# A change to a kernel

A Trainium2 kernel in raw Bass. Each change is traced through the code before it is run; then its result is given, and at the end why.

## The inputs

From the reference program:

~~~python
kernel_name = 'mk_seq_postln_d1_jaxref_r4_dfec09'
_drawn_inputs = setup_inputs
def setup_inputs(seed: int=0):
    np.random.seed(seed)
    _w = jnp.asarray
    def _L0_attn_setup():
        import jax, jax.numpy as jnp
        import numpy as np
        B, T, C = (4, 512, 256)
        NUM_HEADS = 16
        OUT_DIM = 256
        HEAD_DIM = OUT_DIM // NUM_HEADS
        key = jax.random.key(seed)
        kx, kk, kq, kv, kp = jax.random.split(key, 5)
        return {'x': jax.random.normal(kx, (B, T, C), dtype=jnp.float32), 'W_key': jax.random.normal(kk, (OUT_DIM, C), dtype=jnp.float32), 'W_query': jax.random.normal(kq, (OUT_DIM, C), dtype=jnp.float32), 'W_value': jax.random.normal(kv, (OUT_DIM, C), dtype=jnp.float32), 'W_proj': jax.random.normal(kp, (OUT_DIM, OUT_DIM), dtype=jnp.float32)}
    _L0_attn_in = _L0_attn_setup()
    def _L0_ffn_setup():
        import jax, jax.numpy as jnp
        import numpy as np
        DIM = 256
        NUM_EXPERTS = 8
        HIDDEN = 1024
        CAP_FACTOR = 2.0
        B, S = (4, 512)
        key = jax.random.key(seed)
        ks = jax.random.split(key, 6)
        scale_r = 1.0 / np.sqrt(DIM)
        scale_1 = 1.0 / np.sqrt(DIM)
        scale_2 = 1.0 / np.sqrt(HIDDEN)
        return {'x': jax.random.normal(ks[0], (B, S, DIM), dtype=jnp.float32), 'router_w': jax.random.uniform(ks[1], (NUM_EXPERTS, DIM), jnp.float32, -scale_r, scale_r), 'w1': jax.random.uniform(ks[2], (NUM_EXPERTS, DIM, HIDDEN), jnp.float32, -scale_1, scale_1), 'b1': jax.random.uniform(ks[3], (NUM_EXPERTS, HIDDEN), jnp.float32, -scale_1, scale_1), 'w2': jax.random.uniform(ks[4], (NUM_EXPERTS, HIDDEN, DIM), jnp.float32, -scale_2, scale_2), 'b2': jax.random.uniform(ks[5], (NUM_EXPERTS, DIM), jnp.float32, -scale_2, scale_2)}
    _L0_ffn_in = _L0_ffn_setup()
    _d = {'L0_attn_x': _L0_attn_in['x'], 'L0_attn_W_key': _L0_attn_in['W_key'], 'L0_attn_W_query': _L0_attn_in['W_query'], 'L0_attn_W_value': _L0_attn_in['W_value'], 'L0_attn_W_proj': _L0_attn_in['W_proj'], 'L0_ffn_router_w': _L0_ffn_in['router_w'], 'L0_ffn_w1': _L0_ffn_in['w1'], 'L0_ffn_b1': _L0_ffn_in['b1'], 'L0_ffn_w2': _L0_ffn_in['w2'], 'L0_ffn_b2': _L0_ffn_in['b2']}
    _x0 = _d['L0_attn_x']
    _d['L0_attn_x'] = jax.random.normal(jax.random.fold_in(jax.random.key(seed), 1), (8, 512, 256), dtype=_x0.dtype)
    del _x0
    return _d
def setup_inputs(seed=0):
    import zlib
    import numpy as np
    out = dict(_drawn_inputs(seed))
    spreads = {}
    factors = {'L0_ffn_b1': 8.0, 'L0_ffn_b2': 8.0}
    for name, (base, spread) in spreads.items():
        noise = np.random.default_rng([zlib.crc32(name.encode()), seed]).standard_normal(out[name].shape)
        drawn = base * np.exp(spread * noise) if base else spread * noise
        out[name] = jnp.asarray(drawn.astype(out[name].dtype))
    for name, factor in factors.items():
        out[name] = (out[name] * factor).astype(out[name].dtype)
    return out
~~~

## The kernel

This version passes the check below. Parts that the changes do not touch are left out, as marked.

~~~python
import numpy as np
import concourse.bass as bass
from concourse import mybir
from contextlib import ExitStack
F32 = mybir.dt.float32
F32R = mybir.dt.float32r
BF16 = mybir.dt.bfloat16
I32 = mybir.dt.int32
U32 = mybir.dt.uint32
ALU = mybir.AluOpType
ACT = mybir.ActivationFunctionType
AX = mybir.AxisListType
P = 128
B, T, C = 8, 512, 256
H, D = 16, 16
E, HID = 8, 1024
CAP = int(T * 2.0 / E) + 1
KC = C // P
TT = T // P
KH = HID // P
PAIRS = H // 2
GROUPS = H // 4
VW = 32
BIG_NEG = -1.0e30
EPS = 1e-5
S_SCALE = float(C) ** -1 * float(D) ** -0.5
O_SCALE = float(C) ** -0.5 * float(C) ** -0.5
K_PARTS = (0, 0, 1, 1, 0, 2)
Q_PARTS = (0, 1, 0, 1, 2, 0)
BLOCKS = len(K_PARTS) + len(Q_PARTS)
KQ = len(K_PARTS) * D
KM = KQ + 3
ST_UNITS = (((0, 0, 0),), ((0, 1, 0), (0, 3, 384)), ((0, 2, 0), (1, 2, 256)), ((1, 0, 0),), ((1, 1, 0), (1, 3, 384)))
UP = len(ST_UNITS)
ST_AT = {(h, kb): (u, c) for u, unit in enumerate(ST_UNITS) for h, kb, c in unit}
N_UNITS = [(qb, h - heads + 1, heads) for h in range(H) for qb, heads in ((3, 1), (2, 1), (1, 2), (0, 4)) if (h + 1) % heads == 0]
NU = len(N_UNITS)
N_QUARTER = NU // 4
ST_RING, N_RING, PT_RING = 2, 3, 4
STAGES = (
# ... lines 41 to 75 left out
NAT_LEAD = 3
HH = H // 2
HALF = T // 2
B_AT = 64
EARLY = 6
ROUNDS = -(-CAP // 8)
PIECES = 4
CUT_AT = [(B - 1, 12 + 3 * piece) for piece in range(2 * PIECES)]
NEXT_CUT_AT, NEXT_LOW_AT = ((B, 1), (B, 12)), (B, 11)
PICK_AT = ((B - 2, 33), (B - 2, 35), (B, 3))
ROUND_AT = [(B - 1, place) for place in (11, 12, 14, 15, 17, 18, 20, 21, 23, 24, 26, 27, 29, 31, 33, 35, 37)]
STARTED = [(-2, stage, n) for stage in ("qk", "v", "stack") for n in range(4)]
STARTED += [(-1, "stack", 0), (-1, "nmcut", 0), (-1, "nm", 0)]
AV_PLACES = (4, 5, 6, 7)
BY_ACT = ("qk", "v", "nm", "ot")
BY_DVE = ("onorm", "proj", "pick", "picked")
# ... lines 92 to 136 left out
def numbers(stages):
    return {x: n for n, x in enumerate(x for x in steps() if x[0] in stages)}
def pick_round(nc, link, pool, best, at, r):
    src, eight = pool[r % 2], slice(8 * r, 8 * r + 8)
    link(nc.vector.max(best[:, eight], src[:, :]))
    link(nc.vector.max_index(at[:, eight], best[:, eight], src[:, :]))
    if r + 1 < ROUNDS:
        link(nc.vector.match_replace(pool[(r + 1) % 2][:, :], best[:, eight], src[:, :], -1.0))
def take_halves(nc, halves, scores, seqs):
    n = (seqs.stop - seqs.start) * E
    for half in range(2):
        yield nc.vector.tensor_copy(halves[:, :, half * B_AT:half * B_AT + n],
                                    scores[:, 2 * half:2 * half + 2, seqs, :].rearrange("p t b e -> p t (b e)"))
def put_halves(nc, ps, halves, n, ident):
    for t in range(2):
        ins = nc.tensor.transpose(ps[0:B_AT + n, t * P:(t + 1) * P], halves[:, t, 0:B_AT + n], ident[:, :])
    return ins
def turn_halves(nc, ps, best_f, best, n, ident):
    rows = B_AT + n
    for row, first, last, at in ((P, 0, 1, 0), (1, P, 0, 4 * n + B_AT)):
        for x, begin, col in ((best_f, first, 0), (best, first, n), (best, last, 3 * n), (best_f, last, 2 * n)):
            ins = nc.tensor.transpose(ps[0:row, at + col:at + col + rows], x[:, begin:begin + row], ident[0:rows, 0:rows])
    return ins
def piece_of(part, name, piece):
    if name == "w1":
        return part[:, piece * KC // PIECES, (piece % 2) * HID // 2:(piece % 2 + 1) * HID // 2]
    return part[:, piece * KH // PIECES:(piece + 1) * KH // PIECES, :]
def weight_parts(ahead, name, slot):
    m, n = (KC, HID) if name == "w1" else (KH, C)
    both = ahead[name][:, slot, :].bitcast(F32R).rearrange("p (i m n) -> p i m n", i=2, m=m)
    return both[:, 0, :, :], both[:, 1, :, :]
def attention(nc, block, both, ctx, xt_d, x_d, wqkv_d, wp_d, wpn_d, rw_d, x1_d, acc_d, ident, mirror, halves, scores, chosen, w1_d, w2_d, b1_d, ahead):
    def sb(name, shape, dt):
        return ctx.enter_context(nc.sbuf_tensor(name, shape, dt))
    def pb(name, shape, dt=F32):
        return ctx.enter_context(nc.psum_tensor(name, shape, dt))
    def sem(name):
        return both.enter_context(nc.semaphore(name))
# ... lines 175 to 205 left out
    half = sb("half", [P, TT], F32)
# ... lines 207 to 279 left out
    part_d = nc.dram_tensor("part_d", [2, 2, 3, 2, P, T], BF16).ap()
# ... lines 281 to 283 left out
    def is_first(stage, b):
        return stage in ("qk", "v") and b == 0
    def stage_bank(stage, b, n):
        return st_ps[act_no[(stage, b, n)] % ST_RING] if is_first(stage, b) else stage_ps[turn_no[(stage, b, n)] % 2]
    seen = {"x1_out": x1_out, "scored": scored, "left_in": left_in, "dve_free": dve_free, "dve_last": len(dve_no)}
    @block.sync
    def _(sp):
        def store_rows(b):
            sp.wait_ge(x1_ready, TT * (b + 1))
            for dst in (x1_d, acc_d):
                sp.dma_start(dst[b * T:(b + 1) * T, :].rearrange("(t p) n -> p t n", p=P), res[:, b % 2, :, :]).then_inc(x1_out, 16)
        seen["store_rows"] = store_rows
        def load_xt(b):
            sp.dma_start(xt[:, :, :], xt_d[:, b * T:(b + 1) * T].rearrange("(k p) n -> p k n", p=P)).then_inc(xt_in, 16)
        sp.dma_start(pt[:, 0, 0:3, :], wqkv_d.rearrange("(k p) n -> p k n", p=P)).then_inc(w_in, 16)
        load_xt(0)
        sp.dma_start(rw[:, :, :], rw_d.rearrange("(k p) n -> p k n", p=P)).then_inc(rw_in, 16)
        for stage, b, n in steps():
            if stage == "split" and b + 1 < B:
                sp.wait_ge(x_split, b + 1)
                load_xt(b + 1)
                if b == 0:
                    sp.dma_start(wpn[:, :, :], wpn_d.rearrange("(k p) n -> p k n", p=P)).then_inc(wpn_in, 16)
                    sp.dma_start(wp[:, :, 0:C], wp_d.rearrange("(k p) n -> p k n", p=P)).then_inc(wp_in, 16)
            elif stage == "res":
                if b >= 2:
                    sp.wait_ge(x1_out, 32 * (b - 1))
                sp.dma_start(res[:, b % 2, :, :], x_d[b * T:(b + 1) * T, :].rearrange("(t p) n -> p t n", p=P)).then_inc(res_in[b % 2], 16)
            elif stage == "qk":
                tile, which, half_ = 4 * b + n, n % 2, n // 2
                sp.wait_ge(qk_first, tile + 1)
                sp.wait_ge(qk_rest, tile + 1)
                if b >= 2:
                    sp.wait_ge(stack_in[half_][b % 2], 16 * BLOCKS * (b // 2))
                for part in range(3):
                    sp.dma_start(part_d[which, b % 2, part, half_, :, :], parts[:, tile % 2, part, :]).then_inc(parts_out[tile % 2], 16)
            elif stage == "stack":
                for parity in range(2):
                    sp.wait_ge(parts_out[parity], 48 * (2 * b + n + 1))
                if b >= 2:
                    sp.wait_ge(st_done, ((b - 2) * PAIRS + 4 * (n + 1)) * UP)
                for which, stack, blocks in ((0, qst, Q_PARTS), (1, kst, K_PARTS)):
                    for at, part in enumerate(blocks):
                        src = part_d[which, b % 2, part, n, :, :].rearrange("(h d) n -> d h n", d=D)
                        sp.dma_start(stack[at:KQ:len(blocks), b % 2, HH * n:HH * (n + 1), :], src).then_inc(stack_in[n][b % 2], 16)
                if (b, n) == (B - 1, 1):
                    sp.wait_ge(x_split, B)
                    sp.wait_ge(qk_rest, 4 * B)
                    sp.dma_start(ahead["b1"][:, :, :], b1_d.rearrange("p (e m) -> p e m", e=E)).then_inc(ahead["b1_in"], 16)
                    sp.dma_start(ahead["w1_raw"][:, :, :], w1_d[0].rearrange("(k p) n -> p k n", p=P)).then_inc(ahead["w1_in"], 16)
                    sp.dma_start(ahead["w2_raw"][:, :, :], w2_d[0].rearrange("(k p) n -> p k n", p=P)).then_inc(ahead["w2_in"], 16)
            elif stage == "picked":
                sp.wait_ge(left_out, 2)
                sp.dma_start(chosen["left_f"][0:EARLY, :], end_no[:, :]).then_inc(left_in, 16)
                sp.dma_start(chosen["left_gate"][0:EARLY, :], end_gate[:, :]).then_inc(left_in, 16)
            elif stage == "load":
                sp.wait_ge(ahead["w1_cut"], PIECES)
                sp.dma_start(ahead["w1_raw"][:, :, :], w1_d[1].rearrange("(k p) n -> p k n", p=P)).then_inc(ahead["w1_in"], 16)
                sp.wait_ge(ahead["w2_cut"], PIECES)
                sp.dma_start(ahead["w2_raw"][:, :, :], w2_d[1].rearrange("(k p) n -> p k n", p=P)).then_inc(ahead["w2_in"], 16)
            elif stage == "x1" and n == TT - 1 and b < B - 1:
                store_rows(b)
        sp.wait_ge(left_in, 32)
        sp.wait_ge(dve_ready, dve_no[("proj", B - 1, TT - 1)] + 1)
# ... lines 348 to 350 left out
        def link(ins):
            made[0] += 1
            ins.then_inc(pool_step, 1)
            pool.wait_ge(pool_step, made[0])
        link(nc.gpsimd.memset(ident[:, :], 0.0))
        link(nc.gpsimd.affine_select(out=ident[:, :], in_=ident[:, :], compare_op=ALU.not_equal, fill=1.0, base=0,
                                     pattern=[[-1, P]], channel_multiplier=1))
# ... lines 358 to 369 left out
        for stage, b, n in steps():
# ... lines 371 to 421 left out
        def finish_row(b, n):
            act.wait_ge(rstd_ready, b + 1)
            row = res[:, b % 2, n, :]
            nc.scalar.activation(row, row, ACT.Identity, bias=shift[:, n:n + 1], scale=rstd[:, n:n + 1]).then_inc(x1_ready, 1)
        def exponentials(b):
            act.wait_ge(lg_ready, b + 1)
            if b >= 1:
                act.wait_ge(scored, b)
            nc.scalar.activation(lge[:, :, :], lg[:, :, :], ACT.Exp).then_inc(lexp, 1)
        seen.update(finish_row=finish_row, exponentials=exponentials)
        for stage, b, n in steps():
# ... lines 433 to 496 left out
    def _(dve):
        made = [0]
        def link(ins):
            made[0] += 1
            ins.then_inc(dve_step, 1)
            dve.wait_ge(dve_step, made[0])
# ... lines 503 to 506 left out
        def logits(b):
            u = scores[:, :, b, :]
            dve.wait_ge(dve_free, dve_no[("proj", b, TT - 1)] + 1)
            link(nc.vector.tensor_reduce(out=lmax[:, :], in_=u, axis=AX.X, op=ALU.max))
            if b >= 1:
                dve.wait_ge(lexp, b)
            link(nc.vector.tensor_tensor(lg[:, :, :], u, lmax[:, :].unsqueeze(2).to_broadcast([P, TT, E]), ALU.subtract))
            dve.wait_ge(rstd_ready, b + 1)
            nc.vector.tensor_tensor(lg[:, :, :], lg[:, :, :], rstd[:, :].unsqueeze(2).to_broadcast([P, TT, E]), ALU.mult).then_inc(lg_ready, 1)
        def shares(b):
            dve.wait_ge(lexp, b + 1)
            link(nc.vector.tensor_reduce(out=lsum[:, :], in_=lge[:, :, :], axis=AX.X, op=ALU.add))
            link(nc.vector.reciprocal(linv[:, :], lsum[:, :]))
            nc.vector.tensor_tensor(scores[:, :, b, :], lge[:, :, :], linv[:, :].unsqueeze(2).to_broadcast([P, TT, E]), ALU.mult).then_inc(scored, 1)
        seen.update(logits=logits, shares=shares)
        for stage, b, n in steps():
# ... lines 523 to 616 left out
            elif stage == "joined":
# ... lines 618 to 629 left out
                nc.vector.tensor_tensor(chosen["tok_no"][:, 0:EARLY, :], no[:, :].rearrange("p (b e) -> p b e", b=EARLY),
                                        base_i[:, :].unsqueeze(2).to_broadcast([P, EARLY, E]), ALU.add).then_inc(dve_free, 1)
                a_no, a_by, b_no, b_by = (ends[:, at:at + early] for at in (0, early, 2 * early + B_AT, 3 * early + B_AT))
                nc.vector.tensor_tensor(end_side[:, :], a_by, b_by, ALU.is_ge).then_inc(dve_step, 1)
                nc.vector.tensor_tensor(end_gate[:, :], a_by, b_by, ALU.max).then_inc(left_out, 1)
                nc.vector.scalar_tensor_tensor(end_no[:, :], a_no, -float(HALF), b_no, ALU.add, ALU.subtract).then_inc(dve_step, 1)
                made[0] += 2
                dve.wait_ge(dve_step, made[0])
                link(nc.vector.tensor_tensor(end_no[:, :], end_no[:, :], end_side[:, :], ALU.mult))
                nc.vector.scalar_tensor_tensor(end_no[:, :], end_no[:, :], float(HALF), b_no, ALU.add, ALU.add).then_inc(left_out, 1)
            elif stage == "score" and b < B - 1:
                shares(b)
    @block.tensor
    def _(pe):
        pe.wait_ge(w_split, 1)
        for stage, b, n in steps():
# ... lines 646 to 759 left out
            elif stage == "pick":
                pe.wait_ge(scored, EARLY)
                pe.wait_ge(halved, 2)
                put_halves(nc, ps, halves, early, ident).then_inc(dve_ready, 1)
            elif stage == "picked":
                pe.wait_ge(best_ready, 1)
                turn_halves(nc, ps, best_f, best, early, ident).then_inc(dve_ready, 1)
            elif stage == "joined":
                pe.wait_ge(sides_in, 2)
                pe.wait_ge(bases, 3)
                nc.tensor.matmul(stage_bank("picked", b, n)[:, 0:2 * early], mirror[:, :], sides[:, 2 * early + B_AT:],
                                 start=True, stop=True).then_inc(mirrored, 1)
    return seen
LEFT = B
CHUNKS = ((0, 1, 2), (3, 4, 5), (6, 7, LEFT))
NC = len(CHUNKS)
LATE = B - EARLY
JOBS = [(0, 0), (0, 1), (1, 0), (1, 1), (0, 2), (1, 2)] + [(e, c) for e in range(2, E - 1) for c in range(NC)]
JOBS += [(E - 1, c) for c in (2, 0, 1)]
NQ = len(JOBS)
H_RING, Y_RING, TOK_RING, G_RING = 3, 2, 3, 3
TURN_AT, FETCH_AT = 6, 5
LO_BY_POOL = 2
PICKED_AT, JOINED_AT = (2, 1), (2, 2)
ROWS_AT, LAST_ROWS_AT = (-1, 3), (-1, 3)
ROUNDS_IN = (3, 8, 6)
DOWN_AT = (2, 5, 8)
def reach(tile):
    return EARLY * T if tile < EARLY else B * T
def rows_of(tile):
    return B if tile == LEFT else P
def job(q):
    e, c = JOBS[q]
    return e, CHUNKS[c], sum(rows_of(j) for j in CHUNKS[c])
FIRST_JOB = {e: min(q for q in range(NQ) if JOBS[q][0] == e) for e in range(E)}
LAST_JOB = {e: max(q for q in range(NQ) if JOBS[q][0] == e) for e in range(E)}
FINISH = [((NQ - 2, 0), "load", 6), ((NQ - 2, 1), "load", 7), ((NQ - 2, 4), "norm", 6), ((NQ - 2, 7), "norm", 7),
          ((NQ - 1, 0), "load", 0), ((NQ - 1, 1), "load", 1), ((NQ - 1, 3), "load", 2), ((NQ - 1, 4), "norm", 0),
          ((NQ - 1, 5), "load", 3), ((NQ - 1, 8), "load", 4), ((NQ - 1, 9), "load", 5)]
FINISH += [((NQ - 1, 9), "norm", b) for b in range(1, 6)]
FIN_NO = {b: n for n, b in enumerate(b for _, stage, b in FINISH if stage == "load")}
FIN_OWN = 4
def low_at(stage, e, piece):
    if e == 1:
        return -1, 4 + piece
    q, m = cut_at("cut1" if stage == "low1" else "cut2", e)
    m += (2 if stage == "low1" else 3) + piece
    return q + m // (KH + 2), m % (KH + 2)
def cut_at(stage, e):
    if stage == "cut1":
        return FIRST_JOB[e] - 2, 1
    return max(FIRST_JOB[e] - 2, LAST_JOB[e - 2] + 1 if e >= 2 else 0), 4
def expert_steps():
# ... lines 813 to 815 left out
    for q in range(-1, NQ):
        for m in range(KH + 2):
# ... lines 818 to 835 left out
            if (q, m) == JOINED_AT:
                yield "joined", 0, 0
            if m == (1 if q < 0 else TURN_AT + 2 if q + 2 == LAST_JOB[0] else TURN_AT) and q + 2 < NQ:
                yield "turn", q + 2, 0
            if m == FETCH_AT and TOK_RING <= q + 3 < NQ:
                yield "fetch", q + 3, 0
            if q >= 0 and m in DOWN_AT:
                yield "down", q, m // 3
            for e in range(1, E):
                for stage in ("low1", "low2") if e > 1 else ("low2",):
                    for piece in range(PIECES):
                        if (q, m) == low_at(stage, e, piece):
                            yield stage, e, piece
def adds_before():
    out = {}
    for q, (e, c) in enumerate(JOBS):
        for j in CHUNKS[c]:
            out[q, j] = {}
            for x in range(B + 1) if j == LEFT else (j, LEFT):
                adders = [JOBS[qq][0] for qq in range(q) if x in CHUNKS[JOBS[qq][1]]]
                out[q, j][x] = max([n + 1 for n, adder in enumerate(adders) if adder != e], default=0)
    return out
ADDS = adds_before()
def experts(nc, block, both, ctx, seen, x1_d, acc_d, w1_d, w2_d, b2_d, out_d, ident, mirror, halves, scores, chosen, ahead):
    def sb(name, shape, dt):
        return ctx.enter_context(nc.sbuf_tensor(name, shape, dt))
    def sem(name):
        return both.enter_context(nc.semaphore(name))
    late = LATE * E
    tok_no, gate, left_f, left_gate = (chosen[n] for n in ("tok_no", "gate", "left_f", "left_gate"))
# ... lines 866 to 885 left out
    tok = [ahead["tok0"], ahead["tok1"]] + [sb(f"tok{n}", [P, 3, C], F32) for n in range(2, TOK_RING)]
# ... lines 887 to 892 left out
    fin_own = sb("fin", [P, FIN_OWN, TT, C], F32)
    fin = [fin_own[:, n, :, :] for n in range(FIN_OWN)]
    for raw in (w1_raw[:, :, :].rearrange("p k n -> p (k n)"), w2_raw[:, :, :].rearrange("p m n -> p (m n)")):
        fin += [raw[:, n * TT * C:(n + 1) * TT * C].rearrange("p (t n) -> p t n", t=TT) for n in range(2)]
    stats2 = sb("stats2", [P, TT, 6], F32)
    mv2 = sb("mv2", [P, B, TT, 2], F32)
    ve2 = sb("ve2", [P, B, TT], F32)
    nmean = sb("nmean", [P, B, TT], F32)
    half2 = sb("half2", [P, TT], F32)
    rstd2 = sb("rstd2", [P, B, TT], F32)
    shift2 = sb("shift2", [P, B, TT], F32)
    tp_ps = [ctx.enter_context(nc.psum_tensor(f"tp_ps{n}", [P, T], F32)) for n in range(KC)]
    h_ps = [ctx.enter_context(nc.psum_tensor(f"h_ps{n}", [P, T], F32)) for n in range(H_RING)]
    y_ps = [ctx.enter_context(nc.psum_tensor(f"y_ps{n}", [P, T], F32)) for n in range(Y_RING)]
    pick_ps = ctx.enter_context(nc.psum_tensor("pick_ps", [P, T], F32))
    rows_ready = sem("rows_ready")
    rows_taken = sem("rows_taken")
    dve_step2 = sem("dve_step2")
    bases = sem("bases2")
    best_ready = sem("best_ready2")
    best_t = sem("best_t")
    left_in = sem("left_in2")
# ... lines 915 to 918 left out
    picked = sem("picked")
# ... lines 920 to 924 left out
    tp_done = sem("tp_done")
    tp_hi = sem("tp_hi")
    tp_lo = sem("tp_lo")
    h_done = sem("h_done")
    g_done = sem("g_done")
    g_hi, g_lo = sem("g_hi"), sem("g_lo")
    y_done = sem("y_done")
    y_out = sem("y_out")
    y_ready = sem("y_ready")
    added = [sem(f"added{n}") for n in range(B + 1)]
    fin_in = [sem(f"fin_in{n}") for n in range(B)]
    fin_step = sem("fin_step")
    fin_var, fin_rstd, fin_done = sem("fin_var"), sem("fin_rstd"), sem("fin_done")
    fin_out = sem("fin_out")
    @block.sync
    def _(sp):
        def load_w1(e):
            sp.wait_ge(w1_cut, PIECES * e)
            sp.dma_start(w1_raw[:, :, :], w1_d[e].rearrange("(k p) n -> p k n", p=P)).then_inc(w1_in, 16)
        def load_w2(e):
            sp.wait_ge(w2_cut, PIECES * e)
            sp.dma_start(w2_raw[:, :, :], w2_d[e].rearrange("(k p) n -> p k n", p=P)).then_inc(w2_in, 16)
        sp.dma_start(b2[:, :, :], b2_d.rearrange("e c -> (e c)").rearrange("(o n) -> o n", o=1).to_broadcast([P, E * C])).then_inc(b2_in, 16)
        load_w1(2)
        for stage, q, n in expert_steps():
            if stage == "lastrows":
                seen["store_rows"](B - 1)
            elif stage == "low1" and n == PIECES - 1 and q + 1 < E:
                load_w1(q + 1)
            elif stage == "low2" and n == PIECES - 1 and q + 1 < E:
                load_w2(q + 1)
            elif stage == "load":
                at = FIN_NO[q]
                sp.wait_ge(added[q], 16 * E)
                sp.wait_ge(added[LEFT], 16 * E)
                if at >= FIN_OWN:
                    sp.wait_ge(w1_cut, PIECES * E)
                    sp.wait_ge(w2_cut, PIECES * E)
                sp.dma_start(fin[at], acc_d[q * T:(q + 1) * T, :].rearrange("(t p) n -> p t n", p=P)).then_inc(fin_in[at], 16)
            elif stage == "joined":
                sp.wait_ge(left_out, 2)
                sp.dma_start(left_f[EARLY:B, :], end_no[:, :]).then_inc(left_in, 16)
                sp.dma_start(left_gate[EARLY:B, :], end_gate[:, :]).then_inc(left_in, 16)
        sp.wait_ge(fin_out, 16 * B)
    @block.gpsimd
    def _(pool):
        def choice(e, j):
            return left_no[:, e:e + 1] if j == LEFT else tok_no[:, j, e:e + 1]
        def gather(q):
            e, tiles, _ = job(q)
            if q >= TOK_RING:
                pool.wait_ge(tp_done, KC * (q - TOK_RING + 1))
            if LEFT in tiles:
                pool.wait_ge(picked, 2)
                pool.wait_ge(seen["x1_out"], 32 * B)
            for at, j in enumerate(tiles):
                nc.gpsimd.indirect_dma_start(tok[q % TOK_RING][0:rows_of(j), at, :], None, x1_d[0:reach(j), :],
                                             bass.IndirectOffsetOnAxis(ap=choice(e, j), axis=0)).then_inc(tok_in[q % TOK_RING], 16)
        nc.gpsimd.iota(base_i[:, :, :], pattern=[[T, LATE], [0, E]], base=EARLY * T + HALF, channel_multiplier=0).then_inc(bases, 1)
        nc.gpsimd.iota(lbase_i[:, :], pattern=[[0, E]], base=0, channel_multiplier=T).then_inc(bases, 1)
        nc.gpsimd.memset(half2[:, :], -0.5).then_inc(bases, 1)
        pool.wait_ge(seen["dve_free"], seen["dve_last"])
        gather(2)
        for stage, q, n in expert_steps():
            if stage == "fetch":
                gather(q)
            elif stage == "up" and q < LO_BY_POOL:
                _, _, cols = job(q)
                at = KH * q + n
                if q >= 2 and n == 0:
                    pool.wait_ge(y_done, 3 * (q - 1))
                pool.wait_ge(g_hi, at + 1)
                nc.gpsimd.tensor_tensor(h_lo[:, q % 2, n, 0:cols], g[:, at % G_RING, 0:cols],
                                        h_hi[:, q % 2, n, 0:cols].bitcast(F32), ALU.subtract).then_inc(g_lo, 1)
            elif stage == "down":
                e, tiles, _ = job(q)
                j = tiles[n]
                pool.wait_ge(y_ready, 3 * q + n + 1)
                for other, count in ADDS[q, j].items():
                    if count:
                        pool.wait_ge(added[other], 16 * count)
                nc.gpsimd.indirect_dma_start(acc_d[0:reach(j), :], bass.IndirectOffsetOnAxis(ap=choice(e, j), axis=0),
                                             y[0:rows_of(j), j, :], None, compute_op=ALU.add).then_inc(added[j], 16)
            elif stage == "norm":
                at = FIN_NO[q]
                pool.wait_ge(bases, 3)
                pool.wait_ge(fin_var, 2 * (at + 1))
                nc.gpsimd.tensor_tensor(rstd2[:, at, :], ve2[:, at, :], half2[:, :], ALU.pow).then_inc(fin_rstd, 1)
                pool.wait_ge(fin_rstd, 2 * at + 1)
                nc.gpsimd.tensor_tensor(shift2[:, at, :], nmean[:, at, :], rstd2[:, at, :], ALU.mult).then_inc(fin_rstd, 1)
    @block.scalar
    def _(act):
        for stage, q, n in expert_steps():
            if stage == "turn":
                _, _, cols = job(q)
                for k in range(KC):
                    act.wait_ge(tp_done, KC * q + k + 1)
                    if q >= TOK_RING:
                        act.wait_ge(h_done, KH * (q - TOK_RING + 1))
                    nc.scalar.activation(tt_hi[:, q % TOK_RING, k, 0:cols], tp_ps[k][:, 0:cols], ACT.Copy).then_inc(tp_hi, 1)
            elif stage == "up":
                e, _, cols = job(q)
                at = KH * q + n
                if at == 0:
                    act.wait_ge(ahead["b1_in"], 16)
                act.wait_ge(h_done, at + 1)
                if at >= G_RING:
                    act.wait_ge(g_lo, at - G_RING + 1)
                nc.scalar.activation(g[:, at % G_RING, 0:cols], h_ps[at % H_RING][:, 0:cols], ACT.Gelu,
                                     bias=b1[:, e, n:n + 1]).then_inc(g_done, 1)
                if q >= 2 and n == 0:
                    act.wait_ge(y_done, 3 * (q - 1))
                act.wait_ge(g_done, at + 1)
                nc.scalar.activation(h_hi[:, q % 2, n, 0:cols], g[:, at % G_RING, 0:cols], ACT.Copy).then_inc(g_hi, 1)
            elif stage in ("cut1", "cut2"):
                raw, hi, came, done = (w1_raw, w1_hi, w1_in, w1_top) if stage == "cut1" else (w2_raw, w2_hi, w2_in, w2_top)
                if q >= 2 and stage == "cut1":
                    act.wait_ge(h_done, KH * (LAST_JOB[q - 2] + 1))
                elif q >= 2:
                    act.wait_ge(y_done, 3 * (LAST_JOB[q - 2] + 1))
                act.wait_ge(came, 16 * (q + 1))
                nc.scalar.activation(hi[q % 2], raw[:, :, :], ACT.Copy).then_inc(done, PIECES)
            elif stage == "lastlog":
                seen["exponentials"](B - 1)
            elif stage == "lastrows":
                for t in range(TT):
                    seen["finish_row"](B - 1, t)
        def store(b, at):
            act.wait_ge(fin_done, TT * (at + 1))
            act.dma_start(out_d[b * T:(b + 1) * T, :].rearrange("(t p) n -> p t n", p=P), fin[at]).then_inc(fin_out, 16)
        for b, at in FIN_NO.items():
            act.wait_ge(fin_rstd, 2 * (at + 1))
            for t in range(TT):
                row = fin[at][:, t, :]
                nc.scalar.activation(row, row, ACT.Identity, bias=shift2[:, at, t:t + 1], scale=rstd2[:, at, t:t + 1]).then_inc(fin_done, 1)
            if at:
                store(last, at - 1)
            last = b
        store(last, B - 1)
    @block.vector
    def _(dve):
        made = [0]
        def link(ins):
            made[0] += 1
            ins.then_inc(dve_step2, 1)
            dve.wait_ge(dve_step2, made[0])
        for stage, q, n in expert_steps():
            if stage == "turn":
                _, _, cols = job(q)
                for k in range(KC):
                    dve.wait_ge(tp_hi, KC * q + k + 1)
                    nc.vector.tensor_tensor(tt_lo[:, q % TOK_RING, k, 0:cols], tp_ps[k][:, 0:cols],
                                            tt_hi[:, q % TOK_RING, k, 0:cols].bitcast(F32), ALU.subtract).then_inc(tp_lo, 1)
            elif stage == "lastlog":
                seen["logits"](B - 1)
# ... lines 1080 to 1083 left out
            elif stage == "round":
                if n == 0:
                    dve.wait_ge(rows_ready, 1)
                    nc.vector.tensor_copy(row_pool[0][:, :], pick_ps[0:both_halves, 0:HALF]).then_inc(rows_taken, 1)
                    dve.wait_ge(rows_taken, 1)
                pick_round(nc, link, row_pool, best, best_at, n)
                if n == ROUNDS - 1:
                    nc.vector.tensor_copy(best_f[:, :], best_at[:, :]).then_inc(best_ready, 1)
            elif stage == "picked":
                dve.wait_ge(best_t, 1)
                nc.vector.tensor_copy(sides[:, :], pick_ps[:, 0:4 * late + B_AT]).then_inc(sides_in, 1)
                nc.vector.tensor_copy(ends[:, :], pick_ps[0:1, 4 * late + B_AT:8 * late + 2 * B_AT]).then_inc(sides_in, 1)
            elif stage == "joined":
                second = [pick_ps[:, at * late:(at + 1) * late] for at in range(2)]
# ... lines 1098 to 1102 left out
                link(nc.vector.tensor_tensor(end_no[:, :], end_no[:, :], end_side[:, :], ALU.mult))
                nc.vector.scalar_tensor_tensor(end_no[:, :], end_no[:, :], float(HALF), b_no, ALU.add, ALU.add).then_inc(left_out, 1)
                dve.wait_ge(mirrored, 1)
                link(nc.vector.tensor_tensor(first_side[:, :], sides[:, late:2 * late], second[1], ALU.is_ge))
# ... lines 1107 to 1109 left out
                link(nc.vector.tensor_tensor(no[:, :], no[:, :], second[0], ALU.add))
                nc.vector.tensor_tensor(tok_no[:, EARLY:B, :], no[:, :].rearrange("p (b e) -> p b e", b=LATE), base_i[:, :, :], ALU.add).then_inc(picked, 1)
                dve.wait_ge(left_in, 32)
                dve.wait_ge(seen["left_in"], 32)
                nc.vector.tensor_tensor(left_no[:, :], left_f[:, :], lbase_i[:, :], ALU.add).then_inc(picked, 1)
            elif stage in ("low1", "low2"):
                name, raw, hi, lo, top, done = (("w1", w1_raw, w1_hi, w1_lo, w1_top, w1_cut) if stage == "low1" else
# ... lines 1117 to 1120 left out
            elif stage == "up" and q >= LO_BY_POOL:
# ... lines 1122 to 1125 left out
                if q == LO_BY_POOL and n == 0:
                    dve.wait_ge(g_lo, at)
                dve.wait_ge(g_hi, at + 1)
                nc.vector.tensor_tensor(h_lo[:, q % 2, n, 0:cols], g[:, at % G_RING, 0:cols],
                                        h_hi[:, q % 2, n, 0:cols].bitcast(F32), ALU.subtract).then_inc(g_lo, 1)
            elif stage == "down":
                e, tiles, _ = job(q)
                j, at = tiles[n], 3 * q + n
                rows, before = rows_of(j), sum(j in CHUNKS[c] for _, c in JOBS[:q])
                dve.wait_ge(y_done, at + 1)
                if at == 0:
                    dve.wait_ge(b2_in, 16)
                if before:
                    dve.wait_ge(added[j], 16 * before)
                nc.vector.tensor_tensor(y[0:rows, j, :], y_ps[at % Y_RING][0:rows, 0:C], b2[0:rows, e, :], ALU.add).then_inc(y_out, 1)
                dve.wait_ge(y_out, at + 1)
                by = left_gate[:, e:e + 1] if j == LEFT else gate[:, j, e:e + 1]
                nc.vector.tensor_scalar(y[0:rows, j, :], y[0:rows, j, :], by, None, ALU.mult).then_inc(y_ready, 1)
            elif stage == "norm":
                at = FIN_NO[q]
                dve.wait_ge(fin_in[at], 16)
                for t in range(TT):
                    nc.vector.bn_stats(stats2[:, t, :], fin[at][:, t, :]).then_inc(fin_step, 1)
                dve.wait_ge(fin_step, 2 * TT * at + TT)
                for t in range(TT):
                    nc.vector.bn_aggr(mv2[:, at, t, :], stats2[:, t, :]).then_inc(fin_step, 1)
                dve.wait_ge(fin_step, 2 * TT * (at + 1))
                nc.vector.tensor_scalar_add(ve2[:, at, :], mv2[:, at, :, 1], EPS).then_inc(fin_var, 1)
                nc.vector.tensor_scalar_mul(nmean[:, at, :], mv2[:, at, :, 0], -1.0).then_inc(fin_var, 1)
    @block.tensor
    def _(pe):
        for stage, q, n in expert_steps():
            e, tiles, cols = job(q) if stage in ("turn", "up", "down") else (0, (), 0)
            if stage == "turn":
                pe.wait_ge(tok_in[q % TOK_RING], 48 * (q // TOK_RING + 1))
                for k in range(KC):
                    if q:
                        pe.wait_ge(tp_lo, KC * (q - 1) + k + 1)
                    for at, j in enumerate(tiles):
                        rows = rows_of(j)
                        ins = nc.tensor.transpose(tp_ps[k][:, at * P:at * P + rows], tok[q % TOK_RING][0:rows, at, k * P:(k + 1) * P],
                                                  ident[0:rows, 0:rows])
                    ins.then_inc(tp_done, 1)
            elif stage == "rows":
                pe.wait_ge(seen["dve_free"], seen["dve_last"])
                pe.wait_ge(seen["scored"], B)
                pe.wait_ge(halved, 2)
                put_halves(nc, pick_ps, halves, late, ident).then_inc(rows_ready, 1)
            elif stage == "picked":
                pe.wait_ge(best_ready, 1)
                turn_halves(nc, pick_ps, best_f, best, late, ident).then_inc(best_t, 1)
            elif stage == "joined":
                pe.wait_ge(sides_in, 2)
                nc.tensor.matmul(pick_ps[:, 0:2 * late], mirror[:, :], sides[:, 2 * late + B_AT:],
                                 start=True, stop=True).then_inc(mirrored, 1)
            elif stage == "up":
                at = KH * q + n
                if n == 0:
                    pe.wait_ge(tp_hi, KC * (q + 1))
                    pe.wait_ge(tp_lo, KC * (q + 1))
                    pe.wait_ge(w1_cut, PIECES * (e + 1))
                if at >= H_RING:
                    pe.wait_ge(g_done, at - H_RING + 1)
                units = slice(n * P, (n + 1) * P)
                terms = [(w, x, k) for w, x in ((w1_hi, tt_hi), (w1_hi, tt_lo), (w1_lo, tt_hi)) for k in range(KC)]
                for i, (w, x, k) in enumerate(terms):
                    ins = nc.tensor.matmul(h_ps[at % H_RING][:, 0:cols], w[e % 2][:, k, units], x[:, q % TOK_RING, k, 0:cols],
                                           start=i == 0, stop=i == len(terms) - 1)
                ins.then_inc(h_done, 1)
            elif stage == "down":
                at, rows = 3 * q + n, rows_of(tiles[n])
                if n == 0:
                    pe.wait_ge(g_hi, KH * (q + 1))
                    pe.wait_ge(g_lo, KH * (q + 1))
                    pe.wait_ge(w2_cut, PIECES * (e + 1))
                if at >= Y_RING:
                    pe.wait_ge(y_out, at - Y_RING + 1)
                toks = slice(n * P, n * P + rows)
                terms = [(x, w, m) for m in range(KH) for x, w in ((h_hi, w2_hi), (h_lo, w2_hi), (h_hi, w2_lo))]
                for i, (x, w, m) in enumerate(terms):
                    ins = nc.tensor.matmul(y_ps[at % Y_RING][0:rows, 0:C], x[:, q % 2, m, toks], w[e % 2][:, m, :],
                                           start=i == 0, stop=i == len(terms) - 1)
                ins.then_inc(y_done, 1)
def build(nc, xt_d, x_d, wqkv_d, wp_d, wpn_d, rw_d, w1_d, b1_d, w2_d, b2_d, out_d):
    x1_d = nc.dram_tensor("x1", [B * T, C], F32).ap()
    acc_d = nc.dram_tensor("acc", [B * T, C], F32).ap()
    with ExitStack() as both:
        def sb(name, shape, dt):
            return both.enter_context(nc.sbuf_tensor(name, shape, dt))
        ident = sb("ident", [P, P], F32)
        mirror = sb("mirror", [P, P], F32)
        halves = sb("halves", [P, 2, P], F32)
        scores = sb("scores", [P, TT, B, E], F32)
        chosen = {
            "tok_no": sb("tok_no", [P, B, E], U32),
            "gate": sb("gate", [P, B, E], F32),
            "left_f": sb("left_f", [B, E], F32),
            "left_gate": sb("left_gate", [B, E], F32),
        }
        ahead = {
            "w1_raw": sb("w1_raw", [P, KC, HID], F32),
            "w2_raw": sb("w2_raw", [P, KH, C], F32),
            "tok0": sb("tok0", [P, 3, C], F32),
            "tok1": sb("tok1", [P, 3, C], F32),
            "w1": sb("w1_parts", [P, 2, 2 * KC * HID], F32),
            "w2": sb("w2_parts", [P, 2, 2 * KH * C], F32),
            "b1": sb("b1", [P, E, KH], F32),
            "b1_in": both.enter_context(nc.semaphore("b1_in")),
            "w1_top": both.enter_context(nc.semaphore("w1_top")),
            "w2_top": both.enter_context(nc.semaphore("w2_top")),
            "w1_cut": both.enter_context(nc.semaphore("w1_cut")),
            "w2_cut": both.enter_context(nc.semaphore("w2_cut")),
            "w1_in": both.enter_context(nc.semaphore("w1_in")),
            "w2_in": both.enter_context(nc.semaphore("w2_in")),
            "tok_in0": both.enter_context(nc.semaphore("tok_in0")),
            "tok_in1": both.enter_context(nc.semaphore("tok_in1")),
        }
        block = both.enter_context(nc.Block())
        with ExitStack() as ctx:
            seen = attention(nc, block, both, ctx, xt_d, x_d, wqkv_d, wp_d, wpn_d, rw_d, x1_d, acc_d, ident, mirror, halves, scores, chosen, w1_d, w2_d, b1_d, ahead)
        with ExitStack() as ctx:
            experts(nc, block, both, ctx, seen, x1_d, acc_d, w1_d, w2_d, b2_d, out_d, ident, mirror, halves, scores, chosen, ahead)
def kernel(L0_attn_x, L0_attn_W_key, L0_attn_W_query, L0_attn_W_value, L0_attn_W_proj,
# ... lines 1249 to 1267 left out
    args = [nc.dram_tensor(n, a.shape, mybir.dt.from_np(a.dtype), kind="ExternalInput").ap() for n, a in arrays.items()]
    out = nc.dram_tensor("out_0", (B * T, C), F32, kind="ExternalOutput").ap()
# ... lines 1270 to 1273 left out
~~~

## The check

Each version is built for the chip and then run in the instruction-level simulator with its race detector on. The run must end, and the outputs must be finite and agree with the reference within bounds. A version can fail by a data race, a semaphore race, a deadlock, NaN or inf, wrong values, a read of memory that it has not written, or a refusal by the build. The simulator fills memory that was never written with NaN and refuses most reads of bytes that still belong to an earlier tile.

## Change 1, to the kernel above

~~~diff
--- before.py
+++ after.py
@@ -784,6 +784,7 @@
 ROWS_AT, LAST_ROWS_AT = (-1, 3), (-1, 3)
 ROUNDS_IN = (3, 8, 6)
 DOWN_AT = (2, 5, 8)
+SHORT_DOWN_AT = (0, 1, 3)
 def reach(tile):
     return EARLY * T if tile < EARLY else B * T
 def rows_of(tile):
@@ -793,11 +794,16 @@
     return e, CHUNKS[c], sum(rows_of(j) for j in CHUNKS[c])
 FIRST_JOB = {e: min(q for q in range(NQ) if JOBS[q][0] == e) for e in range(E)}
 LAST_JOB = {e: max(q for q in range(NQ) if JOBS[q][0] == e) for e in range(E)}
-FINISH = [((NQ - 2, 0), "load", 6), ((NQ - 2, 1), "load", 7), ((NQ - 2, 4), "norm", 6), ((NQ - 2, 7), "norm", 7),
-          ((NQ - 1, 0), "load", 0), ((NQ - 1, 1), "load", 1), ((NQ - 1, 3), "load", 2), ((NQ - 1, 4), "norm", 0),
-          ((NQ - 1, 5), "load", 3), ((NQ - 1, 8), "load", 4), ((NQ - 1, 9), "load", 5)]
-FINISH += [((NQ - 1, 9), "norm", b) for b in range(1, 6)]
-FIN_NO = {b: n for n, b in enumerate(b for _, stage, b in FINISH if stage == "load")}
+ON_CHIP = CHUNKS[JOBS[NQ - 1][1]]
+FINISH = [((NQ - 2, 0), "load", 6), ((NQ - 2, 1), "load", 7)] + [((NQ - 2, 2), "load", b) for b in ON_CHIP]
+FINISH += [((NQ - 2, 4), "norm", 6), ((NQ - 2, 7), "norm", 7)]
+FINISH += [((NQ - 2, 8), "load", b) for b in (0, 1, 2)]
+FINISH += [((NQ - 1, 0), "norm", 0), ((NQ - 1, 4), "norm", 1)]
+ON_CHIP_AT = [((NQ - 2, 0), "spot", b) for b in ON_CHIP]
+ON_CHIP_AT += [((NQ - 1, 7), "spread", ON_CHIP[0]), ((NQ - 1, 8), "spread", ON_CHIP[1]), ((NQ - 1, 8), "spread", ON_CHIP[2])]
+ON_CHIP_AT += [((NQ - 1, 8), "norm", b) for b in (2,) + ON_CHIP]
+NORMS = [b for _, stage, b in FINISH + ON_CHIP_AT if stage == "norm"]
+FIN_NO = {b: n for n, b in enumerate(NORMS)}
 FIN_OWN = 4
 def low_at(stage, e, piece):
     if e == 1:
@@ -839,8 +845,12 @@
                 yield "turn", q + 2, 0
             if m == FETCH_AT and TOK_RING <= q + 3 < NQ:
                 yield "fetch", q + 3, 0
-            if q >= 0 and m in DOWN_AT:
-                yield "down", q, m // 3
+            down_at = SHORT_DOWN_AT if q == NQ - 2 else DOWN_AT
+            if q >= 0 and m in down_at:
+                yield "down", q, down_at.index(m)
+            for at, stage, b in ON_CHIP_AT:
+                if (q, m) == at:
+                    yield stage, b, 0
             for e in range(1, E):
                 for stage in ("low1", "low2") if e > 1 else ("low2",):
                     for piece in range(PIECES):
@@ -901,10 +911,14 @@
     half2 = sb("half2", [P, TT], F32)
     rstd2 = sb("rstd2", [P, B, TT], F32)
     shift2 = sb("shift2", [P, B, TT], F32)
+    place = sb("place", [P, T], F32)
+    spot_no = sb("spot_no", [P, len(ON_CHIP)], F32)
+    spots = [buf[:, :, :].rearrange("p a c -> p (a c)")[:, 0:T] for buf in tok]
     tp_ps = [ctx.enter_context(nc.psum_tensor(f"tp_ps{n}", [P, T], F32)) for n in range(KC)]
     h_ps = [ctx.enter_context(nc.psum_tensor(f"h_ps{n}", [P, T], F32)) for n in range(H_RING)]
     y_ps = [ctx.enter_context(nc.psum_tensor(f"y_ps{n}", [P, T], F32)) for n in range(Y_RING)]
     pick_ps = ctx.enter_context(nc.psum_tensor("pick_ps", [P, T], F32))
+    spread_ps = [tp_ps, [pick_ps, h_ps[0]], [h_ps[1], h_ps[2]]]
     rows_ready = sem("rows_ready")
     rows_taken = sem("rows_taken")
     dve_step2 = sem("dve_step2")
@@ -936,6 +950,8 @@
     fin_step = sem("fin_step")
     fin_var, fin_rstd, fin_done = sem("fin_var"), sem("fin_rstd"), sem("fin_done")
     fin_out = sem("fin_out")
+    placed, spotted = sem("placed"), sem("spotted")
+    spread_done, spread_in = sem("spread_done"), sem("spread_in")
     @block.sync
     def _(sp):
         def load_w1(e):
@@ -955,7 +971,7 @@
                 load_w2(q + 1)
             elif stage == "load":
                 at = FIN_NO[q]
-                sp.wait_ge(added[q], 16 * E)
+                sp.wait_ge(added[q], 16 * (E - 1 if q in ON_CHIP else E))
                 sp.wait_ge(added[LEFT], 16 * E)
                 if at >= FIN_OWN:
                     sp.wait_ge(w1_cut, PIECES * E)
@@ -965,7 +981,12 @@
                 sp.wait_ge(left_out, 2)
                 sp.dma_start(left_f[EARLY:B, :], end_no[:, :]).then_inc(left_in, 16)
                 sp.dma_start(left_gate[EARLY:B, :], end_gate[:, :]).then_inc(left_in, 16)
-        sp.wait_ge(fin_out, 16 * B)
+        for half in range(2):
+            rows = slice(half * TT // 2, (half + 1) * TT // 2)
+            sp.wait_ge(fin_done, TT * (B - 1) + (half + 1) * TT // 2)
+            sp.dma_start(out_d[NORMS[-1] * T:(NORMS[-1] + 1) * T, :].rearrange("(t p) n -> p t n", p=P)[:, rows, :],
+                         fin[B - 1][:, rows, :]).then_inc(fin_out, 16)
+        sp.wait_ge(fin_out, 16 * (B + 1))
     @block.gpsimd
     def _(pool):
         def choice(e, j):
@@ -996,7 +1017,9 @@
                 pool.wait_ge(g_hi, at + 1)
                 nc.gpsimd.tensor_tensor(h_lo[:, q % 2, n, 0:cols], g[:, at % G_RING, 0:cols],
                                         h_hi[:, q % 2, n, 0:cols].bitcast(F32), ALU.subtract).then_inc(g_lo, 1)
-            elif stage == "down":
+            elif stage == "spot" and q == ON_CHIP[0]:
+                nc.gpsimd.iota(place[:, :].bitcast(I32), pattern=[[1, T]], base=0, channel_multiplier=0).then_inc(placed, 1)
+            elif stage == "down" and q < NQ - 1:
                 e, tiles, _ = job(q)
                 j = tiles[n]
                 pool.wait_ge(y_ready, 3 * q + n + 1)
@@ -1056,11 +1079,10 @@
             act.wait_ge(fin_rstd, 2 * (at + 1))
             for t in range(TT):
                 row = fin[at][:, t, :]
-                nc.scalar.activation(row, row, ACT.Identity, bias=shift2[:, at, t:t + 1], scale=rstd2[:, at, t:t + 1]).then_inc(fin_done, 1)
+                total = spread_ps[-1][t // 2][:, t % 2 * C:(t % 2 + 1) * C] if b == ON_CHIP[-1] else row
+                nc.scalar.activation(row, total, ACT.Identity, bias=shift2[:, at, t:t + 1], scale=rstd2[:, at, t:t + 1]).then_inc(fin_done, 1)
             if at:
-                store(last, at - 1)
-            last = b
-        store(last, B - 1)
+                store(NORMS[at - 1], at - 1)
     @block.vector
     def _(dve):
         made = [0]
@@ -1138,14 +1160,37 @@
                 if before:
                     dve.wait_ge(added[j], 16 * before)
                 nc.vector.tensor_tensor(y[0:rows, j, :], y_ps[at % Y_RING][0:rows, 0:C], b2[0:rows, e, :], ALU.add).then_inc(y_out, 1)
+                if q == NQ - 1:
+                    continue
                 dve.wait_ge(y_out, at + 1)
                 by = left_gate[:, e:e + 1] if j == LEFT else gate[:, j, e:e + 1]
                 nc.vector.tensor_scalar(y[0:rows, j, :], y[0:rows, j, :], by, None, ALU.mult).then_inc(y_ready, 1)
+            elif stage == "spot":
+                n, e = ON_CHIP.index(q), JOBS[NQ - 1][0]
+                dve.wait_ge(tp_done, KC * NQ)
+                if n == 0:
+                    dve.wait_ge(placed, 1)
+                    link(nc.vector.tensor_copy(place[:, :], place[:, :].bitcast(I32)))
+                link(nc.vector.tensor_scalar_add(spot_no[:, n:n + 1], tok_no[:, q, e:e + 1], -float(q * T)))
+                nc.vector.tensor_scalar(spots[n], place[:, :], spot_no[:, n:n + 1], gate[:, q, e:e + 1], ALU.is_equal, ALU.mult).then_inc(spotted, 1)
+            elif stage == "spread" and q != ON_CHIP[-1]:
+                n, at = ON_CHIP.index(q), FIN_NO[q]
+                dve.wait_ge(fin_in[at], 16)
+                for half in range(2):
+                    rows = fin[at][:, 2 * half:2 * half + 2, :].rearrange("p t n -> p (t n)")
+                    dve.wait_ge(spread_done, TT * n + 2 * half + 2)
+                    nc.vector.tensor_tensor(rows, spread_ps[n][half][:, :], rows, ALU.add).then_inc(spread_in, 1)
             elif stage == "norm":
                 at = FIN_NO[q]
                 dve.wait_ge(fin_in[at], 16)
+                if q in ON_CHIP[:-1]:
+                    dve.wait_ge(spread_in, 2 * (ON_CHIP.index(q) + 1))
                 for t in range(TT):
-                    nc.vector.bn_stats(stats2[:, t, :], fin[at][:, t, :]).then_inc(fin_step, 1)
+                    rows = fin[at][:, t, :]
+                    if q == ON_CHIP[-1]:
+                        dve.wait_ge(spread_done, TT * (len(ON_CHIP) - 1) + t + 1)
+                        rows = spread_ps[-1][t // 2][:, t % 2 * C:(t % 2 + 1) * C]
+                    nc.vector.bn_stats(stats2[:, t, :], rows).then_inc(fin_step, 1)
                 dve.wait_ge(fin_step, 2 * TT * at + TT)
                 for t in range(TT):
                     nc.vector.bn_aggr(mv2[:, at, t, :], stats2[:, t, :]).then_inc(fin_step, 1)
@@ -1195,17 +1240,38 @@
             elif stage == "down":
                 at, rows = 3 * q + n, rows_of(tiles[n])
                 if n == 0:
-                    pe.wait_ge(g_hi, KH * (q + 1))
-                    pe.wait_ge(g_lo, KH * (q + 1))
                     pe.wait_ge(w2_cut, PIECES * (e + 1))
+                    if q < NQ - 2:
+                        pe.wait_ge(g_hi, KH * (q + 1))
+                        pe.wait_ge(g_lo, KH * (q + 1))
                 if at >= Y_RING:
                     pe.wait_ge(y_out, at - Y_RING + 1)
                 toks = slice(n * P, n * P + rows)
                 terms = [(x, w, m) for m in range(KH) for x, w in ((h_hi, w2_hi), (h_lo, w2_hi), (h_hi, w2_lo))]
                 for i, (x, w, m) in enumerate(terms):
+                    if n == 0 and q >= NQ - 2 and i % 3 == 0:
+                        pe.wait_ge(g_hi, KH * q + m + 1)
+                        pe.wait_ge(g_lo, KH * q + m + 1)
                     ins = nc.tensor.matmul(y_ps[at % Y_RING][0:rows, 0:C], x[:, q % 2, m, toks], w[e % 2][:, m, :],
                                            start=i == 0, stop=i == len(terms) - 1)
                 ins.then_inc(y_done, 1)
+            elif stage == "spread":
+                n = ON_CHIP.index(q)
+                if n == 0:
+                    pe.wait_ge(tp_lo, KC * NQ)
+                    pe.wait_ge(g_done, KH * NQ)
+                    pe.wait_ge(picked, 2)
+                pe.wait_ge(spotted, n + 1)
+                summed = q == ON_CHIP[-1]
+                if summed:
+                    pe.wait_ge(fin_in[FIN_NO[q]], 16)
+                for t in range(TT):
+                    bank = spread_ps[n][t // 2][:, t % 2 * C:(t % 2 + 1) * C]
+                    if summed:
+                        nc.tensor.matmul(bank, ident[:, :], fin[FIN_NO[q]][:, t, :], start=True, stop=False)
+                    if t == 0:
+                        pe.wait_ge(y_out, 3 * (NQ - 1) + n + 1)
+                    nc.tensor.matmul(bank, spots[n][:, t * P:(t + 1) * P], y[:, q, :], start=not summed, stop=True).then_inc(spread_done, 1)
 def build(nc, xt_d, x_d, wqkv_d, wp_d, wpn_d, rw_d, w1_d, b1_d, w2_d, b2_d, out_d):
     x1_d = nc.dram_tensor("x1", [B * T, C], F32).ap()
     acc_d = nc.dram_tensor("acc", [B * T, C], F32).ap()
~~~

### Trace

1. The diff, in order.
   - Constants: `SHORT_DOWN_AT`, new `FINISH`, `ON_CHIP`, `ON_CHIP_AT`, `NORMS` and `FIN_NO`.
   - `expert_steps`: short down places for job NQ-2; yields "spot", "spread" and more "norm".
   - Storage: `place`, `spot_no`, `spots` (over `tok`), `spread_ps` (over tp, pick and h banks), four semaphores.
   - SP: load waits `E - 1` for on-chip tiles; final store in two halves; `fin_out` target B+1.
   - Pool: an iota; no scatter for the last job.
   - ACT: the last tile is read from PSUM; the last store moves away.
   - DVE: last job skips the gate; spot, spread and norm changes.
   - PE: per-m waits in the down stage of the last two jobs; the spread matmuls.

2. Constants. `JOBS` has 6 + 15 + 3 = 24 entries, so NQ = 24. Job 21 is (7,2), job 22 is (7,0), job 23 is (7,1). `ON_CHIP` is (3,4,5). `NORMS` is 6,7,0,1,2,3,4,5, so `FIN_NO` sends 6→0, 7→1, 0→2, 1→3, 2→4, 3→5, 4→6, 5→7. Parts of `expert_steps` are left out, including where "up" and the FINISH entries are yielded. The printed yields put spots at (22,0), spread 3 at (23,7), and down 2, spreads 4 and 5, then norms 2, 3, 4, 5 at (23,8). DVE meets norms in `FIN_NO` order, so `fin_step` counts 8·at + 4 and 8·(at+1) match.

3. Does an early load miss an addition? Tile 3 gets expert adds 0 to 6, so `added[3]` ends at 112, and `16 * (E - 1)` is 112. `added[LEFT]` reaches 128 with job 21, and SP waits for 128. Jobs 22 adds tokens of tiles 0 to 2 only. Tiles 0 to 2 wait for 128, which pool supplies at (22,0), (22,1), (22,3). All contributions but the last job's are present.

4. Buffers under the loads: `fin[5]` is the second half of w1_raw, and `fin[6]`, `fin[7]` are w2_raw. SP waits for both cut semaphores at 32, and no weight load follows expert 7. The raw bytes are free.

5. Spots over `tok`: `dve.wait_ge(tp_done, KC * NQ)` is 48, reached by job 23's transposes. PE completes matmuls in order, so jobs 21 and 22 have been read as well; no gather comes after 23. Each spot writes columns 0:512 of a 768-column buffer, exactly what PE reads.

6. Who writes `place`? Pool's iota at (22,0), after its down (22,0), with `placed`. That down needs `y_ready` 67, and DVE's own down (22,0) precedes its spot because the down yield precedes `ON_CHIP_AT`. No cycle forms. The in-place int-to-float copy has identical start and width, and is linked. `spot_no` is linked too. Both pointer scalars are SBUF, `spot_no` being F32. Indices below 4096 are exact in fp32.

7. Values: `spots[n][p, i]` equals gate where i is the local token number, else 0. Used as lhsT against `y[:, q, :]`, it gives gate·(y+b2) at the token's row. With `continue`, y stays ungated, so the gate enters once. `y_out` targets 70, 71, 72 match the three downs of job 23. The dtype of `y` is in left-out lines.

8. Are the reused banks free? `tp_lo` 48 follows ACT's `tp_hi` and DVE's read. `g_done` 192 covers the last h_ps reads. `picked` 2 comes after the linked reads of `second`. All three are awaited at n == 0. In each bank, t=0 and t=1 (or 2 and 3) are successive closed groups; clearing bits does not clear data, so the second start keeps the first half. For tile 5, identity start, then spots stop, forms one group per half bank in turn.

9. Deadlock at the tail. PE at (23,7) needs `y_out` 70, from DVE's down at (23,2). PE's down 2 (at=71) needs `y_out` 70. Spread 5 needs `y_out` 72, which DVE posts before waiting on `spread_done` 6 and 8 for spread 4. DVE's norms 0, 1, 2 need loads whose adds pool has issued at (22,3) or earlier. Each wait has an earlier supplier.

10. Short downs and final stores. For job 22, waits 177 to 184 replace the full wait at n=0 and together cover all m before the later downs. ACT stores seven tiles, 112; SP adds two halves for 144 = `16 * (B + 1)`. SP's targets are 30 and 32 of `fin_done`, incremented by ACT alone in order. The halves are t 0:2 and 2:4.

11. PSUM sharing between PE and DVE. In "spread", DVE waits for `TT * n + 2 * half + 2`: 2, 4, 6, 8. Both groups of a bank are then finished before it is read. Is the same true of the last norm? There the wait is `TT * (len(ON_CHIP) - 1) + t + 1`: 9, 10, 11, 12. At t=0 DVE proceeds at 9 and `bn_stats` reads h_ps[1] columns 0:256. PE's t=1 identity and spots matmuls write h_ps[1] columns 256:512, posting 10. No wait makes PE's t=1 follow that read, and DVE's 9 does not cover it. The same repeats at t=2: DVE passes at 11 while PE's t=3 writes h_ps[2].

12. Does another edge close it? Before norm 5, DVE has waited for `spread_done` 8 in spread 4, `fin_in` and its own semaphores; none comes from PE's t=1 of tile 5. The Trainium skill's PSUM page says two engines in one bank and quadrant collide even at disjoint columns, and asks for guarding by bank. By estimated time, PE should finish well before DVE completes norms 2, 3 and 4, so a detector that looks only at actual overlap, or only at bytes, would see nothing. ACT's later read is ordered through `fin_var` and `fin_rstd`.

13. Weighing. Loads, spots, values, counts and deadlock close. What remains is the unordered DVE read beside PE writes in h_ps[1] and h_ps[2] at the last norm. A check ordering accesses by bank should report it; the long DVE lead-in leaves real room for a pass. The forecast is a bank conflict.

Verdict before the run: it fails with a data race (chance of passing: 46 in 100).

### Result

The version failed with a data race.

~~~text
PsumBankConflict: PSUM bank conflict (core 0): DVE READ(h_ps1) and the earlier PE WRITE(h_ps1) both use PSUM bank 3, partitions 0-31, and nothing orders them: the earlier instruction is PE instruction #5304 and engine DVE is only synchronized with PE instructions through #5302.
Prior Instruction I-14802 :  PE Matmult out=[dt.float32@h_ps1_set+256:[[512, 128], [1, 256]]] in=[dt.float32@y_set+1280:[[2304, 128], [1, 256]], dt.float32@tok2_set+128:[[768, 128], [1, 128]]] start_tensor_calc=False stop_tensor_calc=True tile_size=(128, 128) tile_position=(0, 0)  update:S[spread_done]++1
Current Instruction I-11223 : DVE BNStats wait:S[spread_done]>=9 out=[dt.float32@stats2_set:[[24, 128], [1, 6]]] in=[dt.float32@h_ps1_set:[[512, 128], [1, 256]]]  update:S[fin_step]++1
~~~

## Trying a fix

Step 11 found this fault. Bank 3 is `h_ps1`: DVE I-11223 waits `spread_done>=9`, while PE I-14802, #5304, writes at `h_ps1_set+256` for t=1 and posts 10. DVE is synchronized only through #5302. The repair must await 10, then 12 for `h_ps[2]`.

~~~diff
--- before.py
+++ after.py
@@ -1189,5 +1189,5 @@
                     rows = fin[at][:, t, :]
                     if q == ON_CHIP[-1]:
-                        dve.wait_ge(spread_done, TT * (len(ON_CHIP) - 1) + t + 1)
+                        dve.wait_ge(spread_done, TT * (len(ON_CHIP) - 1) + t // 2 * 2 + 2)
                         rows = spread_ps[-1][t // 2][:, t % 2 * C:(t % 2 + 1) * C]
                     nc.vector.bn_stats(stats2[:, t, :], rows).then_inc(fin_step, 1)
~~~

The waits become 10, 10, 12, 12, so all PE writes to each bank finish before `bn_stats` reads it. PE reaches 12 needing only `y_out` 72, `spotted` 3 and the load, all supplied before this norm, so no cycle forms. ACT still follows through `fin_rstd`. No storage or increment changes. The remaining risk is a value or ordering fault in left-out lines that the first stop hid; a pass is likely. Chance of passing: 90 in 100.

The patched version passed the check.

The run confirms that bank-wide waits satisfy the check, including whatever lies past the first stop; the patched version was not run on a chip. The patch cures the fault. What it removes, the possible overlap of the t=0 statistics with PE's t=1 matmuls and of t=2 with t=3, is the fault itself. The one line mends both banks, and the printed "spread" waits already count both groups, so no other place needs it.

## Why change 1 failed

The rule goes by bank and quadrant, not by column: a VectorE read and a TensorE write there need an order even at disjoint columns, as the Trainium skill's PSUM page states. Before the change the norms read `fin` in SBUF, and no VectorE instruction in the printed lines read `h_ps`.

The version could also go wrong on a chip: the skill page measures `PSUM_COLLISION` and mostly wrong read data when such accesses overlap. Whether they would overlap in time here was not run.

The trace in hindsight. Step 11 decided it, with the right pair, bank and threshold, and step 12 rightly found no other edge. The recount agrees on 48, 67, 70 to 72, 112, 144, 177 to 184 and 192. Step 12's estimate that PE finishes well before norm 5 was a guess; the message settles that the checker needs an order regardless. Step 2 rested partly on left-out lines of `expert_steps`. The `y` dtype left open in step 7 is float32 in the message. The patched version settles for the simulator the doubts on loads, values and deadlock.

To carry over. When a VectorE or ScalarE access is moved onto a PSUM bank and quadrant that several TensorE groups fill in turn, check that every one of those groups is ordered before or after it, not just the group whose columns it touches. A wait does this if it counts the group's last matmul, whether it is the access's own or one that it follows through other engines' signals, as ACT's read does through `fin_var` and `fin_rstd`; so does a wait of the group for the access.
